# A change to a kernel

A Trainium2 kernel in raw Bass for eight cores. Each change is traced through the code before it is run; then its result is given, and at the end why.

## The inputs

From the reference program:

~~~python
kernel_name = 'mk_conv_seq_d1_conv_nchw256_4ce75c'
_drawn_inputs = setup_inputs
def setup_inputs(seed: int = 0):
    np.random.seed(seed)
    _w = jnp.asarray
    def _rec_inputs():
        import jax
        import jax.numpy as jnp
        _gk = jax.random.key(seed)
        x = -0.0002928 + 1 * jax.random.normal(jax.random.fold_in(_gk, 1), (4, 256, 64, 64), jnp.float32)
        return x
    x = _rec_inputs()
    def _L0_conv_setup():
        import jax, jax.numpy as jnp
        import numpy as np
        EPS = 1e-05
        key = jax.random.key(seed)
        ks = jax.random.split(key, 6)
        B, C, H, W = (4, 256, 64, 64)
        Cr = C // 4
        return {'x': jax.random.normal(ks[0], (B, C, H, W), dtype=jnp.float32), 'gamma': jax.random.normal(ks[1], (1,), dtype=jnp.float32), 'w1': jax.random.normal(ks[2], (Cr, C), dtype=jnp.float32) * 0.05, 'b1': jax.random.normal(ks[3], (Cr,), dtype=jnp.float32) * 0.05, 'w2': jax.random.normal(ks[4], (C, Cr), dtype=jnp.float32) * 0.05, 'b2': jax.random.normal(ks[5], (C,), dtype=jnp.float32) * 0.05}
    _L0_conv_all = _L0_conv_setup()
    _L0_conv_in = {k: v for k, v in _L0_conv_all.items() if k in ('gamma', 'w1', 'b1', 'w2', 'b2', )}
    del _L0_conv_all
    return {
        "x": x,
        "L0_conv_gamma": _L0_conv_in["gamma"],
        "L0_conv_w1": _L0_conv_in["w1"],
        "L0_conv_b1": _L0_conv_in["b1"],
        "L0_conv_w2": _L0_conv_in["w2"],
        "L0_conv_b2": _L0_conv_in["b2"],
    }
def setup_inputs(seed=0):
    import zlib
    import numpy as np
    out = dict(_drawn_inputs(seed))
    spreads = {}
    factors = {'L0_conv_w1': 3.122}
    for name, (base, spread) in spreads.items():
        noise = np.random.default_rng([zlib.crc32(name.encode()), seed]).standard_normal(out[name].shape)
        drawn = base * np.exp(spread * noise) if base else spread * noise
        out[name] = jnp.asarray(drawn.astype(out[name].dtype))
    for name, factor in factors.items():
        out[name] = (out[name] * factor).astype(out[name].dtype)
    return out
~~~

## The kernel

This version passes the check below. Parts that the changes do not touch are left out, as marked.

~~~python
import math
from collections import namedtuple
from contextlib import ExitStack
import numpy as np
import concourse.bass as bass
from concourse import mybir
F32 = mybir.dt.float32
F16 = mybir.dt.float16
I32 = mybir.dt.int32
ALU = mybir.AluOpType
ACT = mybir.ActivationFunctionType
AX = mybir.AxisListType
CORES = 8
P = 128
BLK = 512
TPB = BLK // P
RING = 4
EXPONENTS = 2
LAG = 4
E_SLOTS = 6
Z_COPIES = 2
EPS = 1e-5
XS = 6
ES = 13
ZS = ES + 12
VAR_SAFE = 1e-3
Tile = namedtuple("Tile", "k kind row blk t v acc first last o kept taken pair bank before")
GROUP = 2
PAIR_TILES = 2
def block_order(NB):
    QB = NB // 2
    columns = [b for i in range(QB) for b in (i, QB + i)]
    return [columns[1], columns[0]] + columns[2:]
def tile_order(NB, NT, CH, slots):
    QB, QT = NB // 2, NT // 2
# ... lines 36 to 40 left out
    own0 = None
    def add(kind, row, blk, t, pv=False, first=False, last=False, kept=(), taken=(), pair=None):
        nonlocal v, o
        other = kind == "other"
        k = len(tiles)
        bank = k % RING if own0 is None else (k - own0) % (RING - 1)
        tiles.append(Tile(k, kind, row, blk, t, v if pv else None, len(accs) if pv else None, first, last,
                          o if other else None, kept, taken, pair, bank, holds.get(bank)))
        holds[bank] = tiles[-1]
        v += pv
        o += other
    def turn(b):
        for k in range(CH):
            add("turn", b, None, k)
# ... lines 55 to 95 left out
def attention_gate_kernel(nc, xt, xq, gamma, w1t, b1, w2t, b2, out):
    NB, _, _, C = xt.shape
    N = NB * BLK
    NT = N // P
    QB, QT = NB // 2, NT // 2
    NQ = N // 2
    R = w1t.shape[1]
    CH = C // P
    assert CH == 2 and NB == 8 and GROUP == 2
    KEEP_SLOTS = 32
    KEEP_COLS = PAIR_TILES * P
# ... lines 107 to 109 left out
    TILES = len(tiles)
    by_v = [tile for tile in tiles if tile.v is not None]
    turns = [tile for tile in tiles if tile.kind == "turn"]
    others = [tile for tile in tiles if tile.o is not None]
    ends = {tile.k: tile for tile in by_v if tile.last}
    keeping = {tile.k: n for n, tile in enumerate(tile for tile in tiles if tile.kept)}
    OTHERS = len(others)
    PER_GROUP = GROUP * NB
    GROUPS = OTHERS // PER_GROUP
    OWN0 = TILES - QB * TPB
    OWN_ACC0 = len(accs) - QB
    PAIR0 = others[-1].k + 1
    PAIRS = (OWN0 - PAIR0) // (2 * TPB)
    TURNED = 2 * CH
    EXP_SLOTS = PER_GROUP + 2
    W_LAG = PER_GROUP + 1
    z_copy, z_prior, newest = {}, {}, {}
    for tile in by_v:
        z_copy[tile.v] = tile.t % Z_COPIES
        z_prior[tile.v] = newest.get((tile.blk, z_copy[tile.v]))
        newest[tile.blk, z_copy[tile.v]] = tile.v
    def column(row):
        return place[row // TPB] * TPB + row % TPB
    with ExitStack() as ctx:
        def sb(name, shape, dt):
            return ctx.enter_context(nc.sbuf_tensor(name, shape, dt))
        def sem(name):
            return ctx.enter_context(nc.semaphore(name))
        xh = sb("xh", [P, CH, N], F16)
        xl = sb("xl", [P, CH, N], F16)
        xTh = sb("xTh", [P, NT, C], F16)
        xTl = sb("xTl", [P, NT, C], F16)
        store = sb("store", [P, EXP_SLOTS, BLK], F32)
        x_in = store[:, 0:NB * TPB * C // BLK, :].rearrange("p s n -> p (s n)").rearrange("p (i t c) -> p i t c", i=NB, t=TPB)
# ... lines 144 to 148 left out
        zsum = sb("zsum", [P, Z_COPIES, NQ], F32)
        shift = sb("shift", [P, NQ], F16)
        TURN_SLOTS = 3
        keep = sb("keep", [P, KEEP_SLOTS, KEEP_COLS], F32)
        xTn = keep[:, 0:TURN_SLOTS * TPB * C // KEEP_COLS, :].rearrange("p s n -> p (s n)").rearrange(
            "p (u t c) -> p u t c", u=TURN_SLOTS, t=TPB)
        s_mem = keep[:, 0:2 * TPB * BLK // KEEP_COLS, :].rearrange("p s n -> p (s n)").rearrange(
            "p (u t n) -> p u t n", u=2, t=TPB)
        t_ring = sb("t_ring", [P, EXPONENTS, BLK], F32)
        e_ring = sb("e_ring", [P, E_SLOTS, BLK], F32)
        eh_ring = sb("eh_ring", [P, RING, BLK], F16)
        el_ring = sb("el_ring", [P, RING, BLK], F16)
        s_wide = eh_ring[:].rearrange("p i (t j) -> p i t j", t=TPB)
        searched = e_ring[:, 0:TPB * C // BLK, :].rearrange("p s n -> p (s n)").rearrange("p (t c) -> p t c", t=TPB)
        identf = sb("identf", [P, P], F32)
        identh = sb("identh", [P, P], F16)
        ones = sb("ones", [P, 1], F32)
        ones16 = sb("ones16", [P, 1], F16)
        zones = sb("zones", [P, 1], F32)
        stats = sb("stats", [P, NT, 6], F32)
        mv = sb("mv", [P, NT, 2], F32)
        ve = sb("ve", [P, NT], F32)
        half = sb("half", [P, NT], F32)
        r0 = sb("r0", [P, NT], F32)
        r1 = sb("r1", [P, NT], F32)
        r2 = sb("r2", [P, NT], F32)
        r3 = sb("r3", [P, NT], F32)
        rs = sb("rs", [P, NT], F32)
# ... lines 177 to 188 left out
        rz = sb("rz", [P, TPB], F32)
        rz_pair = sb("rz_pair", [P, 2, TPB], F16)
# ... lines 191 to 210 left out
        ps = ctx.enter_context(nc.psum_tensor("ps", [P, 8, BLK], F32))
        ACC = RING
        SIDE = RING - 1
        SUM_BANK, MIN_BANK = 7, 6
        W_COL, H_COL, Z_COL = TPB, TPB + NT, TPB + NT + 1
        def side_bank(i):
            return SIDE if i < QB - 1 else 1
        def acc_bank(n):
            return ACC + CH * (n % 2)
# ... lines 220 to 222 left out
        consts = sem("consts")
# ... lines 224 to 254 left out
        row_exp = sem("row_exp")
        sub_done = sem("sub_done")
        copy_done = sem("copy_done")
        eh_done = sem("eh_done")
        e_done = sem("e_done")
        el_done = sem("el_done")
        z_zero = sem("z_zero")
        z_added = [sem(f"z_added{s}") for s in range(E_SLOTS)]
        pv_done = sem("pv_done")
        acc_done = sem("acc_done")
        zrow_done = sem("zrow_done")
        rzrow_done = sem("rzrow_done")
        w_done = sem("w_done")
        zs_done = sem("zs_done")
        rz_done = sem("rz_done")
        zb_done = sem("zb_done")
        cn_done = sem("cn_done")
        rchain = sem("rchain")
        wh_cast = sem("wh_cast")
        wl_cast = sem("wl_cast")
        wcol_ps = sem("wcol_ps")
        wh_done = sem("wh_done")
        wp_done = sem("wp_done")
# ... lines 278 to 290 left out
        def normalised(i):
            return (norm_act, i + 1) if i < 2 else (norm_done, i - 1)
        def added(v):
            return z_added[v % E_SLOTS], 16 * (v // E_SLOTS + 1)
        def wait_apart(eng, *waits):
            for s, value in waits:
                eng.wait_ge(s, value)
            eng.sem_inc(passed, 1)
        def copies_by(tile):
            if tile.pair is not None:
                return len(keeping) + tile.pair * TPB + tile.t + 1
            return len(keeping) + PAIRS * TPB + tile.blk * (TPB - 1) + min(tile.t + 1, TPB - 1)
        def cols(blk):
            return slice(blk * BLK, (blk + 1) * BLK)
        @block.sync
        def _(sp):
            for i, b in enumerate(prepared):
                sp.dma_start(x_in[:, i], xt[b]).then_inc(x_ld[i], 16)
            sp.dma_start(w1T[:], w1t.rearrange("(k p) r -> p k r", p=P)).then_inc(par_in, 16)
            sp.dma_start(w2T[:], w2t).then_inc(par_in, 16)
            sp.dma_start(b1c[:], b1.rearrange("(r a) -> r a", a=1)).then_inc(par_in, 16)
            with nc.allow_non_contiguous_dma(reason="a few hundred bytes"):
                sp.dma_start(b2c[:], b2.rearrange("(k p) -> p k", p=P)).then_inc(par_in, 16)
            sp.dma_start(gam[:], gamma.rearrange("(a g) -> a g", a=1).broadcast_to([P, 1])).then_inc(par_in, 16)
            wait_apart(sp, (w_done, OTHERS))
            for j in range(QB):
                sp.dma_start(y[:, j], xq[j]).then_inc(y_ld[j], 16)
            for j in [*range(QB - 2), QB - 1, QB - 2]:
                if j == QB - 1:
                    wait_apart(sp, (y_pool, CH))
                    sp.dma_start(out[j], y[:, j]).then_inc(y_out, 16)
                    continue
                for k in range(CH):
                    wait_apart(sp, (y_done, j * CH + k + 1))
                    sp.dma_start(out[j][:, k], y[:, j, k]).then_inc(y_out, 16)
            sp.wait_ge(y_out, 16 * (CH * (QB - 1) + 1))
        @block.gpsimd
        def _(pool):
            nc.gpsimd.memset(identf[:], 0.0).then_inc(consts, 1)
            nc.gpsimd.memset(half[:], -0.5).then_inc(consts, 1)
            nc.gpsimd.memset(ones[:], 1.0).then_inc(consts, 1)
            nc.gpsimd.memset(ones16[:], 1.0).then_inc(consts, 1)
            nc.gpsimd.memset(zones[:], float(2.0 ** -ZS)).then_inc(consts, 1)
            pool.wait_ge(consts, 5)
            nc.gpsimd.affine_select(out=identf[:], in_=identf[:], compare_op=ALU.not_equal, fill=1.0, base=0,
                                    pattern=[[-1, P]], channel_multiplier=1).then_inc(consts, 1)
            def power(n):
                pool.wait_ge(ve_done, n + 1)
                s = slice(2 * n * TPB, 2 * (n + 1) * TPB)
                nc.gpsimd.tensor_tensor(r0[:, s], ve[:, s], half[:, s], ALU.pow).then_inc(pow_done, 1)
            def low_transposed(i):
                wait_apart(pool, (xTh_done, i + 1))
                n = prepared[i] * TPB
                nc.gpsimd.tensor_tensor(xTl[:, n:n + TPB, :], xTn[:, i % TURN_SLOTS], xTh[:, n:n + TPB, :], ALU.subtract
                                        ).then_inc(xTl_done, 1)
            def add_sums(tile):
                v = tile.v
                prior = (z_zero, 1) if z_prior[v] is None else added(z_prior[v])
                wait_apart(pool, (e_done, v + 1), prior)
                nc.gpsimd.dma_start(zsum[:, z_copy[v], cols(tile.blk)], e_ring[:, v % E_SLOTS, :], accum_op=ALU.add
                                    ).then_inc(z_added[v % E_SLOTS], 16)
            nc.gpsimd.memset(zsum[:], 0.0).then_inc(z_zero, 1)
            power(0)
            power(1)
            low_transposed(0)
            power(2)
            power(3)
            low_transposed(1)
            for tile in tiles[TURNED:]:
                if tile.kind == "turn" and tile.t == CH - 1:
                    low_transposed(place[tile.row])
                if tile.v is not None:
                    add_sums(tile)
            wait_apart(pool, (y_ld[QB - 1], 16))
            for k in range(CH):
                wait_apart(pool, (gated, k + 1))
                nc.gpsimd.tensor_tensor(y[:, QB - 1, k, :], y[:, QB - 1, k, :], weight[:, cols(k)], ALU.add
                                        ).then_inc(y_pool, 1)
        @block.scalar
        def _(act):
            act.wait_ge(consts, 6)
            nc.scalar.copy(identh[:], identf[:]).then_inc(par_done, 1)
            def normalise(i):
                act.wait_ge(rs_done, 1)
                for t in range(TPB):
                    n = i * TPB + t
                    last = nc.scalar.activation(xTn[:, i, t, :], x_in[:, i, t, :], ACT.Identity, bias=offset[:, n:n + 1],
                                                scale=rs[:, n:n + 1])
                last.then_inc(norm_act, 1)
            def high_transposed(i):
                act.wait_ge(*normalised(i))
                n = prepared[i] * TPB
                nc.scalar.copy(xTh[:, n:n + TPB, :], xTn[:, i % TURN_SLOTS]).then_inc(xTh_done, 1)
            def high(tile):
                act.wait_ge(s_ready, tile.k + 1)
                nc.scalar.copy(xh[:, tile.t, cols(tile.row)], ps[:, tile.bank, :]).then_inc(xh_done, 1)
            def shifts(i):
                act.wait_ge(turned_ps, i + 1)
                nc.scalar.copy(shift[:, cols(i)], ps[:, ACC + i, :]).then_inc(shift_done, 1)
            for i in range(2):
                normalise(i)
# ... lines 392 to 395 left out
            high_transposed(2)
            act.wait_ge(par_in, 16 * 5)
            nc.scalar.mul(nb2[:], b2c[:], -1.0).then_inc(par_done, 1)
            act.wait_ge(xs_ps, 1)
            nc.scalar.copy(x_row[:], ps[0:1, SUM_BANK, :].rearrange("p (t c) -> p t c", t=CH)).then_inc(xrow_done, 1)
            act.wait_ge(shifts_final, 1)
            for i in range(QB):
                shifts(i)
            def keep_rows(tile):
                if tile.o == PER_GROUP:
                    act.wait_ge(xTl_done, NB)
                if not tile.kept:
                    return
                act.wait_ge(s_ready, tile.k + 1)
                pair, slot = tile.kept[0]
                n = len(tile.kept)
                a = (pair * PAIR_TILES % TPB) * P
                step = tile.kept[1][1] - slot if n > 1 else 1
                to = keep[:, slot:slot + step * (n - 1) + 1:step, :]
                frm = ps[:, tile.bank, a:a + n * KEEP_COLS].rearrange("p (s n) -> p s n", s=n)
                nc.scalar.copy(to, frm).then_inc(copy_done, 1)
            def row_exps(tile):
                g = tile.o // PER_GROUP
                act.wait_ge(s_ready, tile.k + 1)
                if tile.v is not None:
                    act.wait_ge(sub_done, tile.v + 1)
                if tile.o >= EXP_SLOTS:
                    act.wait_ge(w_done, tile.o - EXP_SLOTS + 1)
                elif tile.o < PER_GROUP:
                    act.wait_ge(*normalised(tile.o // 2))
                if g >= 2 and tile.o % PER_GROUP == 0:
                    act.wait_ge(zrow_done, g - 1)
                n = column(tile.row)
                nc.scalar.activation(store[:, tile.o % EXP_SLOTS, :], ps[:, tile.bank, :], ACT.Exp,
                                     bias=nbias[:, n:n + 1], scale=float(2.0 ** (-2 * XS)),
                                     accum_out=z_part[:, g % 2, tile.t, tile.blk:tile.blk + 1]).then_inc(row_exp, 1)
            def keep_scores(tile):
                act.wait_ge(s_ready, tile.k + 1)
                act.wait_ge(sub_done, tile.v + 1)
                if tile.pair is not None:
                    nc.scalar.copy(s_mem[:, tile.pair % 2, tile.t, :], ps[:, tile.bank, :]).then_inc(copy_done, 1)
                elif tile.t < TPB - 1:
                    later = slice((tile.t + 1) * P, BLK)
                    nc.scalar.copy(s_mem[:, tile.blk % 2, tile.t, later], ps[:, tile.bank, later]).then_inc(copy_done, 1)
            def exps(v):
                act.wait_ge(sub_done, v + 1)
                if v >= RING:
                    act.wait_ge(pv_done, v - RING + 1)
                nc.scalar.activation(eh_ring[:, v % RING, :], t_ring[:, v % EXPONENTS, :], ACT.Exp).then_inc(eh_done, 1)
                if v >= E_SLOTS:
                    act.wait_ge(el_done, v - E_SLOTS + 1)
                    act.wait_ge(*added(v - E_SLOTS))
                nc.scalar.activation(e_ring[:, v % E_SLOTS, :], t_ring[:, v % EXPONENTS, :], ACT.Exp).then_inc(e_done, 1)
            def high_weight(j):
                act.wait_ge(w_done, OTHERS)
                nc.scalar.copy(wh[:, cols(j)], weight[:, cols(j)]).then_inc(wh_cast, 1)
            for tile in tiles[TURNED:]:
                if tile.kind == "turn":
                    high(tile)
                    if tile.t == CH - 1 and place[tile.row] + 1 < NB:
                        high_transposed(place[tile.row] + 1)
                if tile.kind == "direct":
                    keep_scores(tile)
                if tile.v is not None:
                    exps(tile.v)
                if tile.kind == "other":
                    row_exps(tile)
                    keep_rows(tile)
                if 0 <= tile.k - (OWN0 - 2 * NB) < NB:
                    high_weight(tile.k - (OWN0 - 2 * NB))
                if tile.k == OWN0 + 2:
                    act.wait_ge(wcol_ps, 1)
                    nc.scalar.copy(w_pair[:, :, 0], ps[:, SIDE, W_COL:W_COL + NT]).then_inc(wh_done, 1)
            act.wait_ge(h_ps, 1)
            nc.scalar.activation(hid[:], ps[0:R, SIDE, H_COL:H_COL + 1], ACT.Relu, bias=b1c[:], scale=1.0 / N
                                 ).then_inc(hid_done, 1)
            act.wait_ge(z_ps, 1)
            for k in range(CH):
                nc.scalar.activation(ez[:, k:k + 1], ps[:, SIDE, Z_COL + k:Z_COL + k + 1], ACT.Exp, bias=nb2[:, k:k + 1],
                                     scale=-1.0).then_inc(ez_done, 1)
            act.wait_ge(gchain, 6)
            act.wait_ge(wl_cast, NB)
            for k in range(CH):
                nc.scalar.activation(weight[:, cols(k)], cacc[:, k, cols(QB - 1)], ACT.Copy, scale=gcw[:, k:k + 1]
                                     ).then_inc(gated, 1)
        @block.vector
        def _(dve):
            count = [0]
            def chained(ins):
                count[0] += 1
                ins.then_inc(dchain, 1)
                dve.wait_ge(dchain, count[0])
            def statistics(i):
                dve.wait_ge(x_ld[i], 16)
                for t in range(TPB):
                    last = nc.vector.bn_stats(stats[:, i * TPB + t, :], x_in[:, i, t, :])
                last.then_inc(st_done, 1)
            def variances(i):
                dve.wait_ge(st_done, i + 1)
                for t in range(i * TPB, (i + 1) * TPB):
                    last = nc.vector.bn_aggr(mv[:, t, :], stats[:, t, :])
                last.then_inc(ag_done, 1)
            def guarded(n):
                dve.wait_ge(ag_done, 2 * (n + 1))
                s = slice(2 * n * TPB, 2 * (n + 1) * TPB)
                nc.vector.tensor_scalar(ve[:, s], mv[:, s, 1], EPS, None, ALU.add).then_inc(ve_done, 1)
            def inverse_roots(i, j):
                s = slice(i * TPB, j * TPB)
                dve.wait_ge(pow_done, j // 2)
                dve.wait_ge(ve_done, j // 2)
                chained(nc.vector.tensor_tensor(r1[:, s], r0[:, s], r0[:, s], ALU.mult))
                chained(nc.vector.tensor_tensor(r2[:, s], r1[:, s], ve[:, s], ALU.mult))
                chained(nc.vector.tensor_scalar(r3[:, s], r2[:, s], -0.5 * 2 ** XS, 1.5 * 2 ** XS, ALU.mult, ALU.add))
                chained(nc.vector.tensor_tensor(rs[:, s], r3[:, s], r0[:, s], ALU.mult))
            def tokens(to, i):
                for t in range(TPB):
                    n = i * TPB + t
                    last = nc.vector.tensor_scalar(to[:, t, :], x_in[:, i, t, :], mv[:, n, 0:1], rs[:, n:n + 1],
                                                   ALU.subtract, ALU.mult)
                return last
            def normalise(i):
                if i >= TURN_SLOTS:
                    before = i - TURN_SLOTS
                    dve.wait_ge(xTl_done, before + 1)
                    dve.wait_ge(s_ready, turns[before * CH + CH - 1].k + 1)
                tokens(xTn[:, i % TURN_SLOTS], i).then_inc(norm_done, 1)
            def low_channels(tile):
                dve.wait_ge(xh_done, place[tile.row] * CH + tile.t + 1)
                nc.vector.tensor_tensor(xl[:, tile.t, cols(tile.row)], ps[:, tile.bank, :], xh[:, tile.t, cols(tile.row)],
                                        ALU.subtract).then_inc(xl_done, 1)
            dve.wait_ge(consts, 6)
            for i in range(2):
                statistics(i)
            for i in range(2):
                variances(i)
            guarded(0)
            for i in range(2, NB):
                statistics(i)
                if i == 2:
                    inverse_roots(0, 2)
                    s = slice(0, 2 * TPB)
                    nc.vector.scalar_tensor_tensor(offset[:, s], mv[:, s, 0], -1.0, rs[:, s], ALU.mult, ALU.mult
                                                   ).then_inc(rs_done, 1)
                else:
                    variances(i - 1)
                    if i % 2 == 0:
# ... lines 542 to 561 left out
            with dve.If_ne(search, 0):
                dve.wait_ge(dchain, count[0])
                for i in range(NB):
# ... lines 565 to 567 left out
                    dve.wait_ge(mx_turn, i + 1)
                    nc.vector.tensor_copy(xh[:, :, cols(prepared[i])], ps[:, ACC:ACC + CH, :]).then_inc(mx_xh, 1)
                for r in range(NT):
                    n = column(r)
# ... lines 572 to 588 left out
            def sub(tile):
                dve.wait_ge(s_ready, tile.k + 1)
                if tile.o is not None and tile.o < PER_GROUP and tile.t == 0:
                    dve.wait_ge(shift_done, tile.blk + 1)
                if tile.v >= EXPONENTS:
                    dve.wait_ge(e_done, tile.v - EXPONENTS + 1)
                nc.vector.scalar_tensor_tensor(t_ring[:, tile.v % EXPONENTS, :], ps[:, tile.bank, :], float(2.0 ** (-2 * XS)),
                                               shift[:, cols(tile.blk)], ALU.mult, ALU.subtract).then_inc(sub_done, 1)
            def low_part(v):
                dve.wait_ge(e_done, v + 1)
                if v >= RING:
                    dve.wait_ge(pv_done, v - RING + 1)
                nc.vector.tensor_tensor(el_ring[:, v % RING, :], e_ring[:, v % E_SLOTS, :], eh_ring[:, v % RING, :],
                                        ALU.subtract).then_inc(el_done, 1)
            def add_context(tile):
                n, bank = tile.acc, acc_bank(tile.acc)
                dve.wait_ge(pv_done, tile.v + 1)
                to = cacc[:, :, cols(tile.blk)]
                if n < QB:
                    nc.vector.tensor_copy(to, ps[:, bank:bank + CH, :]).then_inc(acc_done, 1)
                else:
                    dve.wait_ge(acc_done, n)
                    nc.vector.tensor_tensor(to, to, ps[:, bank:bank + CH, :], ALU.add).then_inc(acc_done, 1)
            def row_sums(g):
                dve.wait_ge(row_exp, (g + 1) * PER_GROUP)
                nc.vector.tensor_reduce(z_row[:, g % 2, :], z_part[:, g % 2], AX.X, ALU.add).then_inc(zrow_done, 1)
                dve.wait_ge(zrow_done, g + 1)
                nc.vector.reciprocal(rz_row[:, g % 2, :], z_row[:, g % 2, :]).then_inc(rzrow_done, 1)
                dve.wait_ge(rzrow_done, g + 1)
            def add_weight(tile):
                g = tile.o // PER_GROUP
                to = weight[:, cols(tile.blk)]
                frm = store[:, tile.o % EXP_SLOTS, :]
                if tile.o:
                    dve.wait_ge(w_done, tile.o)
                if g == 0 and tile.t == 0:
                    nc.vector.tensor_scalar(to, frm, rz_row[:, 0, 0:1], None, ALU.mult).then_inc(w_done, 1)
                else:
                    nc.vector.scalar_tensor_tensor(to, frm, rz_row[:, g % 2, tile.t:tile.t + 1], to, ALU.mult, ALU.add
                                                   ).then_inc(w_done, 1)
            def own_sums(i):
                dve.wait_ge(zs_done, i + 1)
                nc.vector.reciprocal(rz[:], ps[:, side_bank(i), 0:TPB]).then_inc(rchain, 1)
                dve.wait_ge(rchain, 3 * i + 1)
                nc.vector.tensor_copy(rz_pair[:, 0, :], rz[:]).then_inc(rchain, 1)
                dve.wait_ge(rchain, 3 * i + 2)
                nc.vector.tensor_tensor(rz_pair[:, 1, :], rz[:], rz_pair[:, 0, :], ALU.subtract).then_inc(rchain, 1)
                dve.wait_ge(rchain, 3 * i + 3)
                if i:
                    dve.wait_ge(zb_done, i)
                nc.vector.tensor_copy(rz_wide[:].rearrange("p a t j -> p (a t) j"),
                                      rz_pair[:].rearrange("p a t -> p (a t)").unsqueeze(2).broadcast_to([P, 2 * TPB, P])
                                      ).then_inc(rz_done, 1)
            def normalise_context(i):
                dve.wait_ge(zb_done, i + 1)
                dve.wait_ge(acc_done, OWN_ACC0 + i + 1)
                for k in range(CH):
                    to = cacc[:, k, cols(i)]
                    nc.vector.scalar_tensor_tensor(to, to, float(2.0 ** -(XS + ZS)), ps[:, side_bank(i), :], ALU.mult, ALU.mult,
                                                   accum_out=csum[:, k, i:i + 1]).then_inc(cn_done, 1)
            def low_weight(j):
                dve.wait_ge(wh_cast, j + 1)
                nc.vector.tensor_tensor(wl[:, cols(j)], weight[:, cols(j)], wh[:, cols(j)], ALU.subtract).then_inc(wl_cast, 1)
            waiting = None
            for k in range(TURNED, TILES + LAG + 2):
                tile = tiles[k] if k < TILES else None
                if tile is not None and tile.v is not None:
                    sub(tile)
                if waiting is not None:
                    low_part(waiting)
                waiting = tile.v if tile is not None else None
                if k - LAG - 1 in ends:
                    add_context(ends[k - LAG - 1])
# ... lines 662 to 674 left out
                if k == OWN0 + 3:
                    dve.wait_ge(wh_done, 1)
                    nc.vector.tensor_tensor(w_pair[:, :, 1], ps[:, SIDE, W_COL:W_COL + NT], w_pair[:, :, 0], ALU.subtract
                                            ).then_inc(wp_done, 1)
                if k == OWN0 + TPB + 1:
                    dve.wait_ge(o_ps, 1)
                    nc.vector.tensor_reduce(osum[:], ps[:, SIDE, 0:2 * CH].rearrange("p (k a) -> p k a", k=CH),
                                            AX.X, ALU.add).then_inc(gchain, 1)
                    nc.vector.tensor_copy(xsum[:], ps[:, SIDE, 2 * CH:3 * CH]).then_inc(xsum_done, 1)
                    dve.wait_ge(gchain, 1)
                    dve.wait_ge(xsum_done, 1)
                    nc.vector.scalar_tensor_tensor(base[:], osum[:], float(2.0 ** -XS), xsum[:], ALU.mult, ALU.add
                                                   ).then_inc(gchain, 1)
                after = k - LAG - OWN0
                if after > TPB and after % TPB == 1 and after // TPB <= QB - 1:
                    own_sums(after // TPB - 1)
                if after == QB * TPB - 1:
                    own_sums(QB - 1)
                if after > TPB and after % TPB == 3 and after // TPB <= QB - 1:
                    normalise_context(after // TPB - 1)
            normalise_context(QB - 1)
            dve.wait_ge(cn_done, QB * CH)
            nc.vector.tensor_reduce(ctot[:], csum[:], AX.X, ALU.add).then_inc(gchain, 1)
            dve.wait_ge(gchain, 3)
            nc.vector.tensor_tensor(pool_in[:], ctot[:], base[:], ALU.add).then_inc(pin_done, 1)
            dve.wait_ge(ez_done, CH)
            nc.vector.tensor_scalar(ez1[:], ez[:], 1.0, None, ALU.add).then_inc(gchain, 1)
            dve.wait_ge(gchain, 4)
            nc.vector.reciprocal(cw[:], ez1[:]).then_inc(gchain, 1)
            dve.wait_ge(gchain, 5)
            dve.wait_ge(par_in, 16 * 5)
            nc.vector.tensor_scalar(gcw[:], cw[:], gam[:], None, ALU.mult).then_inc(gchain, 1)
            dve.wait_ge(gchain, 6)
            for j in range(QB - 1):
                dve.wait_ge(y_ld[j], 16)
                for k in range(CH):
                    nc.vector.scalar_tensor_tensor(y[:, j, k, :], cacc[:, k, cols(j)], gcw[:, k:k + 1], y[:, j, k, :],
                                                   ALU.mult, ALU.add).then_inc(y_done, 1)
        @block.tensor
        def _(pe):
            def sums_x(i):
                pe.wait_ge(x_ld[i], 16)
                for t in range(0, TPB, CH):
                    last = nc.tensor.matmul(ps[0:1, SUM_BANK, :], ones[:], x_in[:, i, t:t + CH, :].rearrange("p t c -> p (t c)"),
                                            start=(i == 0 and t == 0), stop=(i == NB - 1 and t == TPB - CH))
                return last
            def turned_shifts(i):
                pe.wait_ge(wide_done, i + 1)
                for t in range(TPB):
                    last = nc.tensor.matmul(ps[:, ACC + i, t * P:(t + 1) * P], s_wide[:, i, t, :], identh[:],
                                            start=True, stop=True)
                last.then_inc(turned_ps, 1)
            def free_bank(tile):
# ... lines 728 to 738 left out
                if before.v is not None:
                    pe.wait_ge(sub_done, before.v + 1)
            def turned(tile):
                free_bank(tile)
                pe.wait_ge(*normalised(place[tile.row]))
                for t in range(TPB):
                    last = nc.tensor.transpose(ps[:, tile.bank, t * P:(t + 1) * P],
                                               xTn[:, place[tile.row] % TURN_SLOTS, t, tile.t * P:(tile.t + 1) * P], identf[:])
                last.then_inc(s_ready, 1)
# ... lines 748 to 770 left out
            def flipped(tile):
                free_bank(tile)
                pe.wait_ge(copy_done, len(keeping) + (tile.pair + 1) * TPB)
                for i in range(TPB):
                    last = nc.tensor.transpose(ps[:, tile.bank, i * P:(i + 1) * P],
                                               s_mem[:, tile.pair % 2, i, tile.t * P:(tile.t + 1) * P], identf[:])
                last.then_inc(s_ready, 1)
            def context(tile):
                bank = acc_bank(tile.acc)
                pe.wait_ge(el_done, tile.v + 1)
                if tile.first and tile.acc >= 2:
                    pe.wait_ge(acc_done, tile.acc - 1)
                if tile.v == 0:
                    pe.wait_ge(xTl_done, 1)
                    pe.wait_ge(shift_done, QB)
                if tile.o == 2 * PER_GROUP:
                    pe.wait_ge(xTl_done, NB)
                for k in range(CH):
                    for a, c in ((xTh, eh_ring), (xTl, eh_ring), (xTh, el_ring)):
                        last = nc.tensor.matmul(ps[:, bank + k, :], a[:, tile.row, k * P:(k + 1) * P], c[:, tile.v % RING, :],
                                                start=(tile.first and a is xTh and c is eh_ring),
                                                stop=(tile.last and c is el_ring))
                last.then_inc(pv_done, 1)
            def gather_sums(i):
                for s in range(Z_COPIES):
                    pe.wait_ge(*added(newest[i, s]))
                if i == QB - 1:
                    pe.wait_ge(sub_done, by_v[-1].v)
                    pe.wait_ge(copy_done, copies_by(by_v[-1]))
                elif i:
                    pe.wait_ge(cn_done, CH * i)
                else:
                    pe.wait_ge(gchain, 1)
                    pe.wait_ge(xsum_done, 1)
                for t in range(TPB):
                    for s in range(Z_COPIES):
                        last = nc.tensor.matmul(ps[:, side_bank(i), t:t + 1], zsum[:, s, i * BLK + t * P:i * BLK + (t + 1) * P],
                                                zones[:], start=(s == 0), stop=(s == Z_COPIES - 1))
                last.then_inc(zs_done, 1)
            def spread_sums(i):
                pe.wait_ge(rz_done, i + 1)
                for t in range(TPB):
                    for a in range(2):
                        last = nc.tensor.matmul(ps[:, side_bank(i), t * P:(t + 1) * P], rz_wide[:, a, t, :], identh[:],
                                                start=(a == 0), stop=(a == 1))
                last.then_inc(zb_done, 1)
            def weight_columns():
                pe.wait_ge(wl_cast, NB)
                pe.wait_ge(sub_done, tiles[OWN0 - 1].v + 1)
                for t in range(NT):
                    for w in (wh, wl):
                        last = nc.tensor.matmul(ps[:, SIDE, W_COL + t:W_COL + t + 1], w[:, t * P:(t + 1) * P], ones16[:],
                                                start=(w is wh), stop=(w is wl))
                last.then_inc(wcol_ps, 1)
            def other_sums():
                pe.wait_ge(wp_done, 1)
                for k in range(CH):
                    o = 2 * k
                    for t in range(NT):
                        nc.tensor.matmul(ps[:, SIDE, o:o + 2], xTh[:, t, k * P:(k + 1) * P], w_pair[:, t, :],
                                         start=(t == 0), stop=False)
                        last = nc.tensor.matmul(ps[:, SIDE, o:o + 1], xTl[:, t, k * P:(k + 1) * P], w_pair[:, t, 0:1],
                                                start=False, stop=(t == NT - 1))
                for k in range(CH):
                    for t in range(CH):
                        last = nc.tensor.matmul(ps[:, SIDE, 2 * CH + k:2 * CH + k + 1], x_row[0:1, t, k * P:(k + 1) * P],
                                                ones[0:1, :], start=(t == 0), stop=(t == CH - 1))
                last.then_inc(o_ps, 1)
            pe.wait_ge(consts, 6)
            for i in range(4):
                sums_x(i)
            for tile in tiles[:TURNED]:
                turned(tile)
            for i in range(4, NB):
                last = sums_x(i)
            last.then_inc(xs_ps, 1)
            pe.wait_ge(vmin_done, 1)
            nc.tensor.matmul(ps[0:1, MIN_BANK, 0:P], vmin[:], identf[:], start=True, stop=True).then_inc(vminT, 1)
            wait_apart(pe, (flag_done, 1))
            search = pe.alloc_register("search_pe")
# ... lines 851 to 872 left out
            for k in range(TURNED, TILES + LAG):
                if k < TILES:
                    if tiles[k].kind == "turn":
                        turned(tiles[k])
                    elif tiles[k].kind == "flip":
                        flipped(tiles[k])
                    else:
                        scores(tiles[k])
                if k == TURNED + GROUP - 1:
                    pe.wait_ge(par_done, 1)
                    pe.wait_ge(xrow_done, 1)
                    for i in range(QB):
                        turned_shifts(i)
                after = k - LAG - OWN0
                if k - LAG == TILES - 1:
                    gather_sums(QB - 1)
                done = tiles[k - LAG]
                if done.v is not None:
                    context(done)
                if k == OWN0 + 1:
                    weight_columns()
                if k == OWN0 + TPB:
                    other_sums()
                if after >= TPB and after % TPB == 0:
                    gather_sums(after // TPB - 1)
                if after >= TPB and after % TPB == 2:
                    spread_sums(after // TPB - 1)
            spread_sums(QB - 1)
            pe.wait_ge(pin_done, 1)
            for k in range(CH):
                last = nc.tensor.matmul(ps[0:R, SIDE, H_COL:H_COL + 1], w1T[:, k, :], pool_in[:, k:k + 1],
                                        start=(k == 0), stop=(k == CH - 1))
            last.then_inc(h_ps, 1)
            pe.wait_ge(hid_done, 1)
            for k in range(CH):
                last = nc.tensor.matmul(ps[:, SIDE, Z_COL + k:Z_COL + k + 1], w2T[:, k * P:(k + 1) * P], hid[:],
                                        start=True, stop=True)
            last.then_inc(z_ps, 1)
def kernel(x, L0_conv_gamma, L0_conv_w1, L0_conv_b1, L0_conv_w2, L0_conv_b2):
# ... lines 912 to 914 left out
    B, C, H, W = x.shape
    N = H * W
    NB, QB, CH = N // BLK, N // BLK // 2, C // P
# ... lines 918 to 932 left out
    args = [nc.dram_tensor(name, a.shape, mybir.dt.from_np(a.dtype), kind="ExternalInput").ap()
            for name, a in in_maps[0].items()]
    out = nc.dram_tensor("out", in_maps[0]["xq"].shape, F32, kind="ExternalOutput").ap()
# ... lines 936 to 941 left out
~~~

## The check

Each version is built for the chip and then run in the instruction-level simulator with its race detector on. The run must end, and the outputs must be finite and agree with the reference within bounds. A version can fail by a data race, a semaphore race, a deadlock, NaN or inf, wrong values, a read of memory that it has not written, or a refusal by the build. The simulator fills memory that was never written with NaN and refuses most reads of bytes that still belong to an earlier tile.

## Change 1, to the kernel above

~~~diff
--- before.py
+++ after.py
@@ -23,6 +23,7 @@
 XS = 6
 ES = 13
 ZS = ES + 12
+Z_DOWN, Z_FIT = 12, 5
 VAR_SAFE = 1e-3
 Tile = namedtuple("Tile", "k kind row blk t v acc first last o kept taken pair bank before")
 GROUP = 2
@@ -123,8 +124,11 @@
     TURNED = 2 * CH
     EXP_SLOTS = PER_GROUP + 2
     W_LAG = PER_GROUP + 1
+    Z_LATE = 2
     z_copy, z_prior, newest = {}, {}, {}
     for tile in by_v:
+        if tile.v >= len(by_v) - Z_LATE:
+            continue
         z_copy[tile.v] = tile.t % Z_COPIES
         z_prior[tile.v] = newest.get((tile.blk, z_copy[tile.v]))
         newest[tile.blk, z_copy[tile.v]] = tile.v
@@ -164,7 +168,8 @@
         identh = sb("identh", [P, P], F16)
         ones = sb("ones", [P, 1], F32)
         ones16 = sb("ones16", [P, 1], F16)
-        zones = sb("zones", [P, 1], F32)
+        zones = sb("zones", [P, 2], F16)
+        z_pair = sb("z_pair", [P, 2, BLK], F16)
         stats = sb("stats", [P, NT, 6], F32)
         mv = sb("mv", [P, NT, 2], F32)
         ve = sb("ve", [P, NT], F32)
@@ -265,6 +270,9 @@
         zrow_done = sem("zrow_done")
         rzrow_done = sem("rzrow_done")
         w_done = sem("w_done")
+        zt_done = sem("zt_done")
+        zh_done = sem("zh_done")
+        zl_done = sem("zl_done")
         zs_done = sem("zs_done")
         rz_done = sem("rz_done")
         zb_done = sem("zb_done")
@@ -330,8 +338,9 @@
             nc.gpsimd.memset(half[:], -0.5).then_inc(consts, 1)
             nc.gpsimd.memset(ones[:], 1.0).then_inc(consts, 1)
             nc.gpsimd.memset(ones16[:], 1.0).then_inc(consts, 1)
-            nc.gpsimd.memset(zones[:], float(2.0 ** -ZS)).then_inc(consts, 1)
-            pool.wait_ge(consts, 5)
+            nc.gpsimd.memset(zones[:, 0:1], float(2.0 ** (Z_FIT - Z_DOWN))).then_inc(consts, 1)
+            nc.gpsimd.memset(zones[:, 1:2], float(2.0 ** -Z_DOWN)).then_inc(consts, 1)
+            pool.wait_ge(consts, 6)
             nc.gpsimd.affine_select(out=identf[:], in_=identf[:], compare_op=ALU.not_equal, fill=1.0, base=0,
                                     pattern=[[-1, P]], channel_multiplier=1).then_inc(consts, 1)
             def power(n):
@@ -359,7 +368,7 @@
             for tile in tiles[TURNED:]:
                 if tile.kind == "turn" and tile.t == CH - 1:
                     low_transposed(place[tile.row])
-                if tile.v is not None:
+                if tile.v in z_copy:
                     add_sums(tile)
             wait_apart(pool, (y_ld[QB - 1], 16))
             for k in range(CH):
@@ -368,7 +377,7 @@
                                         ).then_inc(y_pool, 1)
         @block.scalar
         def _(act):
-            act.wait_ge(consts, 6)
+            act.wait_ge(consts, 7)
             nc.scalar.copy(identh[:], identf[:]).then_inc(par_done, 1)
             def normalise(i):
                 act.wait_ge(rs_done, 1)
@@ -446,6 +455,12 @@
                     act.wait_ge(el_done, v - E_SLOTS + 1)
                     act.wait_ge(*added(v - E_SLOTS))
                 nc.scalar.activation(e_ring[:, v % E_SLOTS, :], t_ring[:, v % EXPONENTS, :], ACT.Exp).then_inc(e_done, 1)
+            def high_sums(i):
+                act.wait_ge(zt_done, i + 1)
+                if i:
+                    act.wait_ge(zs_done, i)
+                nc.scalar.activation(z_pair[:, 0, :], zsum[:, 0, cols(i)], ACT.Copy, scale=float(2.0 ** -Z_FIT)
+                                     ).then_inc(zh_done, 1)
             def high_weight(j):
                 act.wait_ge(w_done, OTHERS)
                 nc.scalar.copy(wh[:, cols(j)], weight[:, cols(j)]).then_inc(wh_cast, 1)
@@ -463,9 +478,12 @@
                     keep_rows(tile)
                 if 0 <= tile.k - (OWN0 - 2 * NB) < NB:
                     high_weight(tile.k - (OWN0 - 2 * NB))
+                if tile.k >= OWN0 and (tile.k - OWN0 - 7) % TPB == 0 and tile.k >= OWN0 + 7:
+                    high_sums((tile.k - OWN0 - 7) // TPB)
                 if tile.k == OWN0 + 2:
                     act.wait_ge(wcol_ps, 1)
                     nc.scalar.copy(w_pair[:, :, 0], ps[:, SIDE, W_COL:W_COL + NT]).then_inc(wh_done, 1)
+            high_sums(QB - 1)
             act.wait_ge(h_ps, 1)
             nc.scalar.activation(hid[:], ps[0:R, SIDE, H_COL:H_COL + 1], ACT.Relu, bias=b1c[:], scale=1.0 / N
                                  ).then_inc(hid_done, 1)
@@ -523,7 +541,7 @@
                 dve.wait_ge(xh_done, place[tile.row] * CH + tile.t + 1)
                 nc.vector.tensor_tensor(xl[:, tile.t, cols(tile.row)], ps[:, tile.bank, :], xh[:, tile.t, cols(tile.row)],
                                         ALU.subtract).then_inc(xl_done, 1)
-            dve.wait_ge(consts, 6)
+            dve.wait_ge(consts, 7)
             for i in range(2):
                 statistics(i)
             for i in range(2):
@@ -626,13 +644,24 @@
                 else:
                     nc.vector.scalar_tensor_tensor(to, frm, rz_row[:, g % 2, tile.t:tile.t + 1], to, ALU.mult, ALU.add
                                                    ).then_inc(w_done, 1)
+            def whole_sums(i):
+                for s in range(Z_COPIES):
+                    dve.wait_ge(*added(newest[i, s]))
+                nc.vector.tensor_tensor(zsum[:, 0, cols(i)], zsum[:, 0, cols(i)], zsum[:, 1, cols(i)], ALU.add
+                                        ).then_inc(zt_done, 1)
+            def low_sums(i):
+                dve.wait_ge(zh_done, i + 1)
+                nc.vector.scalar_tensor_tensor(z_pair[:, 1, :], zsum[:, 0, cols(i)], float(2.0 ** -Z_FIT), z_pair[:, 0, :],
+                                               ALU.mult, ALU.subtract).then_inc(zl_done, 1)
             def own_sums(i):
                 dve.wait_ge(zs_done, i + 1)
                 nc.vector.reciprocal(rz[:], ps[:, side_bank(i), 0:TPB]).then_inc(rchain, 1)
                 dve.wait_ge(rchain, 3 * i + 1)
-                nc.vector.tensor_copy(rz_pair[:, 0, :], rz[:]).then_inc(rchain, 1)
+                up = float(2.0 ** (ZS - Z_DOWN))
+                nc.vector.tensor_scalar(rz_pair[:, 0, :], rz[:], up, None, ALU.mult).then_inc(rchain, 1)
                 dve.wait_ge(rchain, 3 * i + 2)
-                nc.vector.tensor_tensor(rz_pair[:, 1, :], rz[:], rz_pair[:, 0, :], ALU.subtract).then_inc(rchain, 1)
+                nc.vector.scalar_tensor_tensor(rz_pair[:, 1, :], rz[:], up, rz_pair[:, 0, :], ALU.mult, ALU.subtract
+                                               ).then_inc(rchain, 1)
                 dve.wait_ge(rchain, 3 * i + 3)
                 if i:
                     dve.wait_ge(zb_done, i)
@@ -686,12 +715,20 @@
                     nc.vector.scalar_tensor_tensor(base[:], osum[:], float(2.0 ** -XS), xsum[:], ALU.mult, ALU.add
                                                    ).then_inc(gchain, 1)
                 after = k - LAG - OWN0
-                if after > TPB and after % TPB == 1 and after // TPB <= QB - 1:
+                if after >= 3 and after % TPB == 3 and after < QB * TPB - 1:
+                    whole_sums(after // TPB)
+                if after >= TPB and after % TPB == 0:
+                    low_sums(after // TPB - 1)
+                if after == QB * TPB - 4:
+                    whole_sums(QB - 1)
+                if after == QB * TPB - 2:
+                    low_sums(QB - 1)
+                if after > TPB and after % TPB == 2 and after // TPB <= QB - 1:
                     own_sums(after // TPB - 1)
                 if after == QB * TPB - 1:
                     own_sums(QB - 1)
-                if after > TPB and after % TPB == 3 and after // TPB <= QB - 1:
-                    normalise_context(after // TPB - 1)
+                if after >= 2 * TPB and after % TPB == 0:
+                    normalise_context(after // TPB - 2)
             normalise_context(QB - 1)
             dve.wait_ge(cn_done, QB * CH)
             nc.vector.tensor_reduce(ctot[:], csum[:], AX.X, ALU.add).then_inc(gchain, 1)
@@ -792,20 +829,22 @@
                                                 stop=(tile.last and c is el_ring))
                 last.then_inc(pv_done, 1)
             def gather_sums(i):
-                for s in range(Z_COPIES):
-                    pe.wait_ge(*added(newest[i, s]))
+                pe.wait_ge(zl_done, i + 1)
                 if i == QB - 1:
-                    pe.wait_ge(sub_done, by_v[-1].v)
+                    pe.wait_ge(el_done, by_v[-1].v + 1)
                     pe.wait_ge(copy_done, copies_by(by_v[-1]))
                 elif i:
                     pe.wait_ge(cn_done, CH * i)
                 else:
                     pe.wait_ge(gchain, 1)
                     pe.wait_ge(xsum_done, 1)
+                late = [tile.v % RING for tile in by_v[len(by_v) - Z_LATE:]] if i == QB - 1 else []
+                parts = [(z_pair[:, a, :], zones[:, 0:1]) for a in range(2)]
+                parts += [(ring[:, r, :], zones[:, 1:2]) for r in late for ring in (eh_ring, el_ring)]
                 for t in range(TPB):
-                    for s in range(Z_COPIES):
-                        last = nc.tensor.matmul(ps[:, side_bank(i), t:t + 1], zsum[:, s, i * BLK + t * P:i * BLK + (t + 1) * P],
-                                                zones[:], start=(s == 0), stop=(s == Z_COPIES - 1))
+                    for n, (part, one) in enumerate(parts):
+                        last = nc.tensor.matmul(ps[:, side_bank(i), t:t + 1], part[:, t * P:(t + 1) * P], one,
+                                                start=(n == 0), stop=(n == len(parts) - 1))
                 last.then_inc(zs_done, 1)
             def spread_sums(i):
                 pe.wait_ge(rz_done, i + 1)
@@ -836,7 +875,7 @@
                         last = nc.tensor.matmul(ps[:, SIDE, 2 * CH + k:2 * CH + k + 1], x_row[0:1, t, k * P:(k + 1) * P],
                                                 ones[0:1, :], start=(t == 0), stop=(t == CH - 1))
                 last.then_inc(o_ps, 1)
-            pe.wait_ge(consts, 6)
+            pe.wait_ge(consts, 7)
             for i in range(4):
                 sums_x(i)
             for tile in tiles[:TURNED]:
@@ -884,6 +923,8 @@
                     for i in range(QB):
                         turned_shifts(i)
                 after = k - LAG - OWN0
+                if after > TPB and after % TPB == 3:
+                    spread_sums(after // TPB - 1)
                 if k - LAG == TILES - 1:
                     gather_sums(QB - 1)
                 done = tiles[k - LAG]
@@ -893,10 +934,8 @@
                     weight_columns()
                 if k == OWN0 + TPB:
                     other_sums()
-                if after >= TPB and after % TPB == 0:
+                if after >= TPB and after % TPB == 1:
                     gather_sums(after // TPB - 1)
-                if after >= TPB and after % TPB == 2:
-                    spread_sums(after // TPB - 1)
             spread_sums(QB - 1)
             pe.wait_ge(pin_done, 1)
             for k in range(CH):
~~~

### Trace

**Step 1, hunks in order.**
- Constants: Z_DOWN=12, Z_FIT=5, Z_LATE=2. The last two `v` are left out of z_copy, z_prior and newest.
- `zones` becomes [P,2] F16. `z_pair` [P,2,BLK] F16 is new, 2 KiB per partition.
- Semaphores zt_done, zh_done and zl_done are new.
- Pool: two memsets for zones, so `consts` ends at 7. `add_sums` runs only for v in z_copy.
- ACT: `high_sums` at tiles OWN0+7, +11, +15 and after the loop. Its consts wait is 7.
- DVE: `whole_sums` and `low_sums` are new. `own_sums` rescales by 2^13. `own_sums` and `normalise_context` run later.
- PE: `gather_sums` reads z_pair and the late ring slots. Gather runs at after%4==1 and spread at after%4==3.

**Step 2, consts.** The Pool increments are identf, half, ones, ones16, zones[0] and zones[1], which make 6. Then `pool.wait_ge(consts, 6)`, and affine_select makes 7. The printed waits of ACT, DVE and PE are all 7, so zones is written before PE reads it. 2^-7 and 2^-12 are both normal fp16 values. zones[:,1:2] starts 2 bytes in, which meets the Trainium skill's rule (SBUF) that an operand starts at a multiple of its element size.

**Step 3, skipped adds.** Do the counts of z_added still fit? `added(v)` is 16*(v//6+1) on slot v%6. Only the last two v are missing, and `exps` asks for v-6 at most, which is always added. With own tiles written +0 to +15 relative to OWN0, and t running 0..3 in a block, newest[3,0] and newest[3,1] become +12 and +13. An add six later on a slot cannot start until ACT has waited `added(v - E_SLOTS)`, so no foreign increment meets these waits.

**Step 4, DVE schedule.** QB=4, TPB=4, and the loop's last `after` is 17.
- whole_sums: after 3, 7, 11 give 0, 1, 2; after 12 gives 3.
- low_sums: after 4, 8, 12 give 0, 1, 2; after 14 gives 3. After 16 also matches `after >= TPB and after % TPB == 0`, so low_sums(3) runs a second time.
- own_sums: after 6, 10, 14, 15. normalise_context: after 8, 12, 16, then 3 after the loop.

PE: gather at after 5, 9, 13 and 15; spread at 7, 11, 15 and after the loop.

**Step 5, the repeated low_sums(3).** Does its write of z_pair[:,1] race with gather_sums(3)? Before it on DVE, own_sums(3) at after 15 has executed `dve.wait_ge(zs_done, i + 1)` with 4, which the last gather matmul raises. PE does not read z_pair again, and zsum and z_pair[:,0] are unchanged. zl_done goes to 5, but the only wait for 4 was already met before that increment could occur. The repeat is redundant, and ordered.

**Step 6, reuse of z_pair.** high_sums(i) rewrites half 0 after `zs_done >= i`, so PE has read it. That gather had waited zl_done, so the DVE read in low_sums(i-1) is finished too. low_sums(1) writes half 1 at after 8, behind own_sums(0)'s wait on zs_done 1. low_sums(3) comes before own_sums(2) at after 14; is gather(2) finished? zh_done 4 comes from high_sums(3), which waited zs_done 3. The chain orders it.

**Step 7, first trip for deadlock.** DVE at +7: whole_sums(0) needs the adds of +2 and +3, which need only earlier exponentials. ACT at +7 issues exps first, then high_sums(0). DVE at +8: low_part(+7), then low_sums(0). PE at +9: context(+5), then gather(0), with gchain 1 from DVE +5. DVE at +10: own_sums(0). PE at +11: spread(0), then context(+7). ACT exps(+11) needs pv_done of +7, which depends only on these. No cycle appears.

**Step 8, middle trip.** ACT +11 high_sums(1) needs zt 2 (DVE +11) and zs 1 (PE +9). DVE +12: low_sums(1), then normalise_context(0), with zb_done 1 from PE +11. PE +13: gather(1) needs zl 2 and cn_done 2. DVE +14: own_sums(1). PE +15: spread(1), then context(+11). ACT exps(+15) follows, then high_sums(2) with zs 2. No wait points forward.

**Step 9, last trip.** DVE +16: low_part(+15), low_sums(2), whole_sums(3), normalise_context(1). PE +17: gather(2) on zl 3 and cn 4. ACT high_sums(3) on zt 4 and zs 3. DVE +18: low_sums(3), own_sums(2) giving rz_done 3. PE +19: spread(2), gather(3), context(+15). DVE +19: own_sums(3) on zs 4 and zb 3. After the loop come spread(3) and normalise_context(3). This ends.

**Step 10, PSUM.** gather(3) writes bank 1 (`side_bank`), whose last own tile is +13. The old sub_done wait is gone. Does the new one cover it? `el_done >= by_v[-1].v + 1` needs low_part of +15, which needs its e_done, which needs sub_done for that v, later than sub(+13). The copies are held by the copy_done wait. In bank 3, cn_done separates normalise_context's reads from the next gather, and rz_done separates own_sums' read from spread. gather(0) keeps gchain and xsum_done. The first matmul per column has start, and its partial sum completes before the next column starts, so clearing the bank's bits as the Trainium skill (PSUM) describes loses nothing.

**Step 11, ring reads and small buffers.** The late slots of eh_ring and el_ring have no later writer, and el_done orders both writers. rz and rz_pair in own_sums(3) are rewritten after zs_done 4; PE reached that only after rz_done 3, so own_sums(2)'s broadcast has read them. `rchain` still takes three increments per call.

**Step 12, values.** z_pair holds Z/32, and zones give 2^-7, so the sum is Z·2^-12. The late parts times 2^-12 have the same scale. rz times 2^(25-12) restores 2^25/Z, the old number. A zsum entry adds at most 32 exponentials, each already held in fp16 by eh_ring, so Z/32 stays in range. High plus low keeps about 22 bits. whole_sums folds copy 1 into copy 0, which no later add touches.

**Step 13, legality and space.** The new DVE operands are SBUF at partition 0, so the quadrants agree. Matmuls are fp16 by fp16, 128 by 128 against one column. The growth is 2 KiB; buffers in the omitted lines prevent a total. free_bank, scores, tile_order and kernel are partly omitted; they are outside the diff.

**Step 14, forecast.** No printed line leads to a fault. The riskiest access is the second low_sums(3) write over z_pair, closed by own_sums(3)'s `dve.wait_ge(zs_done, i + 1)`. The remaining doubt is space and the unseen tile order. The version is expected to pass.

Verdict before the run: it passes the check (chance of passing: 86 in 100).

### Result

The version passed the check. It also gave the right result on a Trainium2 chip.

## Why change 1 passed

A near version deadlocked:

~~~text
DeadlockException: Deadlock detected!
simulate(): machine quiescent with 21 timeline(s) still parked — deadlock:
  Core 0: PE waits for DVE, DVE waits for PE.
  The program has branches, so an instruction said to be still to come may never run.
  Core 0: PE is stuck at I-7353 (Matmult, kernel.py:847): cn_done (Sem166) is 0 and must be >= 2. DVE I-3890 (TensorScalarPtr, kernel.py:676) would add 1, but comes 23 instructions after I-3854, where DVE is stuck; 7 more instructions would add to it.
  Core 0: DVE is stuck at I-3854 (EventSemaphore, just before kernel.py:613): s_ready (Sem141) is 206 an
~~~

From that version to this one:

~~~diff
--- before.py
+++ after.py
@@ -726,9 +726,8 @@
                 if after > TPB and after % TPB == 2 and after // TPB <= QB - 1:
                     own_sums(after // TPB - 1)
-                if after > 2 * TPB and after % TPB == 0:
+                if after == QB * TPB - 1:
+                    own_sums(QB - 1)
+                if after >= 2 * TPB and after % TPB == 0:
                     normalise_context(after // TPB - 2)
-                if after == QB * TPB:
-                    own_sums(QB - 1)
-                    normalise_context(QB - 2)
             normalise_context(QB - 1)
             dve.wait_ge(cn_done, QB * CH)
@@ -925,4 +924,8 @@
                         turned_shifts(i)
                 after = k - LAG - OWN0
+                if after > TPB and after % TPB == 3:
+                    spread_sums(after // TPB - 1)
+                if k - LAG == TILES - 1:
+                    gather_sums(QB - 1)
                 done = tiles[k - LAG]
                 if done.v is not None:
@@ -934,7 +937,4 @@
                 if after >= TPB and after % TPB == 1:
                     gather_sums(after // TPB - 1)
-                if after >= TPB and after % TPB == 3:
-                    spread_sums(after // TPB - 1)
-            gather_sums(QB - 1)
             spread_sums(QB - 1)
             pe.wait_ge(pin_done, 1)
~~~

The riskiest point is the loop between PE and DVE around `cn_done`. At after 9, PE runs `gather_sums(1)`, whose `pe.wait_ge(cn_done, CH * i)` asks for 2, and PE issues no further score tile until that is met. Only `normalise_context(0)` can supply the 2. The line `if after >= 2 * TPB and after % TPB == 0:` runs it on DVE at after 8, in the iteration before. Its `zb_done` 1 comes from `spread_sums(0)` on PE at after 7, so both waits point backwards.

The near version wrote `after > 2 * TPB` there. Its first call then came at after 12, and it was `normalise_context(1)`. The message shows this: PE stuck with `cn_done` 0 where 2 is needed, and DVE stuck at an `s_ready` wait with `s_ready` at 206 and the first increment 23 instructions further on. One increment there plus "7 more" makes 8, the number of increments of four calls. To reach after 12, DVE must first subtract score tiles that PE, parked in the gather, has not issued.

The deciding rule comes from the code, confirmed by the message: the call that raises a semaphore must come on its engine before anything that depends on the waiting engine's later work. `gather_sums(QB - 1)` and `own_sums(QB - 1)` moved too, but the stall comes before them.

The trace in hindsight. The forecast was right. Step 8 decided it: DVE +12 runs `normalise_context(0)` and PE +13 waits for `cn_done` 2. Steps 4 and 9 recount correctly, including the second `low_sums(3)` at after 16, which step 5 orders through own_sums(3)'s `zs_done` wait. Step 3 placed `t` as 0 to 3 in the last block, which rests on the left-out part of `tile_order`; step 13 left the space total and `free_bank` open. The pass settles that the build fits and that the omitted order causes no checked fault.

To carry over. When a loop's trigger is moved in a two-engine pipeline, evaluate its condition at the first trip that should fire, and check that this trip raises the semaphore before the raising engine needs anything the waiting engine has still to issue.
